# A change to a kernel

A Trainium2 kernel in Tile. Each change is traced through the code before it is run; then its result is given, and at the end why.

## The inputs

From the reference program:

~~~python
kernel_name = 'mk_prb_d1_jaxref_r4_515a58'
~~~

The reference program's inputs, by name, type and shape:

~~~text
L0_attn_hidden_states: float32 [1, 2048, 512]
L0_attn_w_qkv: float32 [1536, 512]
L0_attn_w_o: float32 [512, 512]
L0_ffn_gate_W_packed: int32 [4096, 256]
L0_ffn_gate_scales: float32 [4096, 16]
L0_ffn_up_W_packed: int32 [4096, 256]
L0_ffn_up_scales: float32 [4096, 16]
L0_ffn_down_W_packed: int32 [512, 2048]
L0_ffn_down_scales: float32 [512, 128]
~~~

## The kernel

This version passes the check below.

~~~python
import math
from contextlib import ExitStack
import concourse.bass as bass
import concourse.tile as tile
from concourse import mybir
from concourse._compat import with_exitstack
from concourse.masks import make_causal_mask, make_identity
F16 = mybir.dt.float16
BF16 = mybir.dt.bfloat16
F32 = mybir.dt.float32
F32R = mybir.dt.float32r
I32 = mybir.dt.int32
AF = mybir.ActivationFunctionType
ALU = mybir.AluOpType
AX = mybir.AxisListType
PSUM = bass.MemoryType.PSUM
P = 128
S = 2048
H = 512
HEADS = 16
D = H // HEADS
NT = S // P
TB = 512
NTB = S // TB
NK = H // P
NOG = H // P
NP = HEADS // 2
FF = 4096
GN = 512
NG = FF // GN
NC = GN // P
EPS = 1e-5
MASKED = -3.0e38
GELU_A = math.sqrt(0.044715)
GELU_B = 0.7978845608028654
SPLIT = 2.0**-12
HIGH = 0xFFFFF000 - (1 << 32)
HIGH_SCALE = (1.0 + SPLIT) / 4.0
MIXED_SCALE = -0.25 / SPLIT
STEPS = NTB * (NTB + 1) * 2
@with_exitstack
def block_kernel(
    ctx: ExitStack,
    tc: tile.TileContext,
    x: bass.AP,
    w_qk: bass.AP,
    w_v: bass.AP,
    w_o: bass.AP,
    packed: bass.AP,
    scales: bass.AP,
    out: bass.AP,
):
    nc = tc.nc
    const = ctx.enter_context(tc.tile_pool(name="const", bufs=1))
    ident = const.tile([P, P], F32, tag="ident", name="ident")
    make_identity(nc, ident)
    mask_qk = const.tile([P, P], F32, tag="mask_qk", name="mask_qk")
    make_causal_mask(nc, mask_qk, mask_val=MASKED)
    ident_h = const.tile([P, P], BF16, tag="ident_h", name="ident_h")
    nc.vector.tensor_copy(ident_h, ident)
    ones_h = const.tile([P, P], BF16, tag="ones_h", name="ones_h")
    nc.vector.memset(ones_h, 1.0)
    ones = const.tile([P, D], F32, tag="ones", name="ones")
    nc.vector.memset(ones, 1.0)
    late = ctx.enter_context(tc.tile_pool(name="late", bufs=1, side="right"))
    aT = [
        [late.tile([P, TB], F32, tag=f"aT{og}_{b}", name=f"aT{og}_{b}") for b in range(NTB)]
        for og in range(NOG)
    ]
    norm_stack = ExitStack()
    norm = norm_stack.enter_context(tc.tile_pool(name="norm", bufs=1, side="right"))
    xnT = [norm.tile([P, NK, TB], F32, tag=f"xnT{b}", name=f"xnT{b}") for b in range(NTB)]
    with (
        tc.manual_schedule(),
        tc.tile_pool(name="small", bufs=4) as small,
        tc.tile_pool(name="wa", bufs=2) as wa,
        tc.tile_pool(name="vals", bufs=1) as vals,
        tc.tile_pool(name="qk", bufs=8) as qkp,
        tc.tile_pool(name="tops", bufs=4) as topsp,
        tc.tile_pool(name="neg", bufs=6) as negp,
        tc.tile_pool(name="probs", bufs=4) as probs,
        tc.tile_pool(name="sums", bufs=5) as sump,
        tc.tile_pool(name="clip", bufs=4) as clipp,
        tc.tile_pool(name="ps_s", bufs=3, space=PSUM) as ps_s,
        tc.tile_pool(name="ps_t", bufs=3, space=PSUM) as ps_t,
        tc.tile_pool(name="ps_1", bufs=1, space=PSUM) as ps_1,
        tc.tile_pool(name="ps_av", bufs=1, space=PSUM) as ps_av,
    ):
        v = [vals.tile([P, 4, H], F32, tag=f"v{b}", name=f"v{b}") for b in range(NTB)]
        parts = [vals.tile([P, 4, P], BF16, tag=f"parts{i}", name=f"parts{i}") for i in range(4)]
        for i in range(4):
            nc.gpsimd.memset(parts[i], 0.0)
        def load_qk(og):
            w = wa.tile([P, NK, 2, P], F32, tag="wqk", name=f"wqk{og}")
            nc.sync.dma_start(out=w, in_=w_qk[og].rearrange("p (k a o) -> p k a o", k=NK, a=2))
            return w
        qT, kT = {}, {}
        def project(og, b, which):
            w = wqk[og]
            ps = ps_1.tile([P, TB], F32, tag="ps1", name=f"ps_qk{og}_{b}_{which}")
            for k in range(NK):
                nc.tensor.matmul(
                    ps,
                    lhsT=w[:, k, which, :],
                    rhs=xnT[b][:, k, :],
                    start=(k == 0),
                    stop=(k == NK - 1),
                )
            t = qkp.tile([P, TB], F32, tag=f"qk{which}", name=f"qk{which}_{og}_{b}")
            (qT, kT)[which][og, b] = t
            if which == 0:
                nc.scalar.activation(t, ps, AF.Copy, scale=1.0 / math.sqrt(D))
            else:
                nc.scalar.copy(t, ps)
        items = [(p, qb) for p in range(NP) for qb in range(NTB)]
        units = []
        for p, qb in items:
            units += [(p, qb, i, c) for i in range(4) for c in range(qb)]
            units += [(p, qb, i, qb) for i in reversed(range(4))]
        steps = [(p, qb, kt) for p, qb in items for kt in range(4 * qb + 4)]
        left = {(p, qb): 4 * (qb + 1) for p, qb in items}
        tops, negs = {}, {}
        def rows_of(p, h):
            j = 2 * (p % 2) + h
            return slice(D * j, D * (j + 1))
        def score_rows(n):
            p, qb, i, c = units[n]
            w = TB if c < qb else (i + 1) * P
            tiles = []
            for h in range(2):
                rows = rows_of(p, h)
                ps = ps_s.tile([P, TB], F32, tag="s", name=f"ps_s{n}_{h}")
                nc.tensor.matmul(
                    ps[:, :w],
                    lhsT=qT[p // 2, qb][rows, i * P : (i + 1) * P],
                    rhs=kT[p // 2, c][rows, :w],
                    start=True,
                    stop=True,
                )
                tiles.append(ps)
            return tiles
        def maxima(n, tiles):
            p, qb, i, c = units[n]
            if (p, qb) not in tops:
                tops[p, qb] = topsp.tile([P, 4, 2, NTB], F32, tag="tops", name=f"tops{p}_{qb}")
            w = TB if c < qb else (i + 1) * P
            for h, ps in enumerate(tiles):
                if c == qb:
                    diag = ps[:, w - P : w]
                    nc.vector.tensor_tensor(diag, diag, mask_qk, ALU.add)
                nc.vector.tensor_reduce(tops[p, qb][:, i, h, c : c + 1], ps[:, :w], AX.X, ALU.max)
            left[p, qb] -= 1
            if left[p, qb] == 0:
                split(n, p, qb)
        due = []
        def split(n, p, qb):
            negm = negp.tile([P, 4, 2], F32, tag="negm", name=f"negm{p}_{qb}")
            nc.vector.tensor_reduce(
                negm, tops[p, qb][:, :, :, : qb + 1], AX.X, ALU.max, negate=True
            )
            buf = parts[2 * (p % 2) + len(negs) % 2]
            part = buf.rearrange("p i (h w) -> p i h w", h=4)[:, :, 2 * (p % 2) : 2 * (p % 2) + 2]
            copy = buf.rearrange("p i (h w) -> p i h w", h=4)[:, :, :2] if p == NP - 1 else None
            for j in range(3):
                nc.gpsimd.tensor_copy(part[:, :, :, j], negm)
                if copy is not None:
                    nc.gpsimd.tensor_copy(copy[:, :, :, j], part[:, :, :, j])
                if j < 2:
                    nc.gpsimd.tensor_tensor(negm, negm, part[:, :, :, j], ALU.subtract)
            due.append((n + 3, p, qb, buf))
        def rows_from_parts():
            _, p, qb, buf = due.pop(0)
            pt = ps_1.tile([P, TB], BF16, tag="ps1", name=f"pm{p}_{qb}")
            for i in range(4):
                nc.tensor.transpose(pt[:, i * P : (i + 1) * P], buf[:, i, :], ident_h)
            negs[p, qb] = negp.tile([P, TB], BF16, tag="neg", name=f"neg{p}_{qb}")
            nc.scalar.copy(negs[p, qb], pt)
        def copy_last():
            for b in range(NTB):
                for t, src in ((qT, qT[NOG - 1, b]), (kT, kT[NOG - 1, b])):
                    which = "01"[t is kT]
                    t[NOG, b] = qkp.tile([P, TB], F32, tag=f"qk{which}", name=f"qk{which}c{b}")
                    nc.sync.dma_start(out=t[NOG, b][:64], in_=src[64:])
        def score_cols(n, other=False):
            p, qb, kt = steps[n]
            c0 = max(0, kt - 4 * qb) * P
            tiles = []
            og, pool = (NOG, ps_s) if other else (p // 2, ps_t)
            for h in range(2):
                rows = rows_of(0 if other else p, h)
                ps = pool.tile([P, TB], F32, tag="s" if other else "t", name=f"ps_t{n}_{h}")
                nc.tensor.matmul(
                    ps[:, c0:],
                    lhsT=kT[og, kt // 4][rows, (kt % 4) * P : (kt % 4 + 1) * P],
                    rhs=qT[og, qb][rows, c0:],
                    start=True,
                    stop=False,
                )
                tiles.append(ps)
            return tiles
        def subtract(n, tiles, other=False):
            p, qb, kt = steps[n]
            c0 = max(0, kt - 4 * qb) * P
            for h, ps in enumerate(tiles):
                first = rows_of(0 if other else p, h).start
                rows = slice(first, first + 3)
                nc.tensor.matmul(
                    ps[:, c0:],
                    lhsT=ones_h[rows, :],
                    rhs=negs[p, qb][rows, c0:],
                    start=False,
                    stop=True,
                )
        def exponentials(n, tiles):
            p, qb, kt = steps[n]
            c0 = max(0, kt - 4 * qb) * P
            prob = probs.tile([P, 2, TB], F32, tag="prob", name=f"prob{n}")
            if kt < 4 * qb:
                for h, ps in enumerate(tiles):
                    nc.scalar.activation(prob[:, h, :], ps, AF.Exp)
                return prob
            for h, ps in enumerate(tiles):
                clip = clipp.tile([P, P], F32, tag="clip", name=f"clip{n}_{h}")
                nc.scalar.activation(clip, ps[:, c0 : c0 + P], AF.Relu, scale=-1.0)
                if c0 + P < TB:
                    nc.scalar.activation(prob[:, h, c0 + P :], ps[:, c0 + P :], AF.Exp)
                nc.scalar.activation(prob[:, h, c0 : c0 + P], clip, AF.Exp, scale=-1.0)
            diag = prob[:, :, c0 : c0 + P]
            nc.gpsimd.affine_select(
                out=diag,
                in_=diag,
                compare_op=ALU.is_ge,
                fill=0.0,
                base=0,
                pattern=[[0, 2], [1, P]],
                channel_multiplier=-1,
            )
            return prob
        avs, sums = {}, {}
        def attend(n, prob):
            p, qb, kt = steps[n]
            if kt == 0:
                avs[p, qb] = ps_av.tile([P, TB], F32, tag="av", name=f"av{p}_{qb}")
            av = avs[p, qb]
            c0 = max(0, kt - 4 * qb) * P
            for h in range(4):
                head = 2 * p + h % 2
                nc.tensor.matmul(
                    av[D * h : D * (h + 1), c0:],
                    lhsT=v[kt // 4][:, kt % 4, D * head : D * (head + 1)] if h < 2 else ones,
                    rhs=prob[:, h % 2, c0:],
                    start=(kt == 0),
                    stop=(kt == 4 * qb + 3),
                )
            if kt == 4 * qb + 3:
                og, half = p // 2, slice(64 * (p % 2), 64 * (p % 2 + 1))
                if p % 2 == 0:
                    sums[og, qb] = sump.tile([P, TB], F32, tag="sums", name=f"sums{og}_{qb}")
                nc.scalar.copy(aT[og][qb][half], av[:64])
                nc.vector.tensor_copy(sums[og, qb][half], av[64:])
                if p % 2 == 1:
                    invert.extend((og, qb, i) for i in range(4))
        invert = []
        def normalize_attention():
            og, qb, i = invert.pop(0)
            part = sums[og, qb][:, i * P : (i + 1) * P]
            nc.vector.reciprocal(part, part)
            dst = aT[og][qb][:, i * P : (i + 1) * P]
            nc.gpsimd.tensor_tensor(dst, dst, part, ALU.mult)
        wqk = {0: None}
        with (
            tc.tile_pool(name="x", bufs=1) as xp,
            tc.tile_pool(name="xn", bufs=2) as xnp,
        ):
            xs = []
            for t in range(NT):
                xt = xp.tile([P, H], F32, tag=f"x{t % 8}", name=f"x{t}")
                nc.sync.dma_start(out=xt, in_=x[t * P : (t + 1) * P, :])
                xs.append(xt)
                if t == 3:
                    wqk[0] = load_qk(0)
                    wv = xp.tile([P, NK, H], F32, tag="wv", name="wv")
                    nc.sync.dma_start(out=wv, in_=w_v.rearrange("p (k o) -> p k o", k=NK))
            wqk[1] = load_qk(1)
            mvs, rstds = {}, {}
            def statistics(b):
                mv = small.tile([P, 4, 2], F32, tag="mv", name=f"mv{b}")
                for i in range(4):
                    st = small.tile([P, 6], F32, tag="st", name=f"st{b}_{i}")
                    nc.vector.bn_stats(st, xs[4 * b + i])
                    nc.vector.bn_aggr(mv[:, i, :], st)
                ve = small.tile([P, 4], F32, tag="ve", name=f"ve{b}")
                nc.vector.tensor_scalar(ve, mv[:, :, 1], EPS, None, ALU.add)
                sd = small.tile([P, 4], F32, tag="sd", name=f"sd{b}")
                nc.scalar.activation(sd, ve, AF.Sqrt)
                q = small.tile([P, 4], F32, tag="q", name=f"q{b}")
                nc.vector.reciprocal(q, sd)
                nc.vector.tensor_tensor(q, q, ve, ALU.mult)
                nc.vector.tensor_tensor(q, q, sd, ALU.add)
                nc.vector.tensor_scalar(q, q, 0.5, None, ALU.mult)
                rstd = small.tile([P, 4], F32, tag="rstd", name=f"rstd{b}")
                nc.vector.reciprocal(rstd, q)
                mvs[b], rstds[b] = mv, rstd
            def normalize(b, i):
                xn = xnp.tile([P, NK, 8, 16], F32, tag="xn", name=f"xn{b}_{i}")
                nc.vector.tensor_scalar(
                    xn,
                    xs[4 * b + i].rearrange("p (b r k) -> p k r b", b=16, r=8),
                    mvs[b][:, i, 0:1],
                    rstds[b][:, i : i + 1],
                    ALU.subtract,
                    ALU.mult,
                )
                pt = ps_t.tile([P, TB], F32, tag="t", name=f"ptx{b}_{i}")
                for k in range(NK):
                    nc.tensor.transpose(
                        pt[:, k * P : (k + 1) * P], xn[:, k].rearrange("p r b -> p (r b)"), ident
                    )
                nc.scalar.copy(
                    xnT[b][:, :, i * P : (i + 1) * P],
                    pt.rearrange("p (k t) -> p k t", k=NK),
                )
            def project_values(t):
                ps = ps_av.tile([P, H], F32, tag="av", name=f"ps_v{t}")
                for k in range(NK):
                    nc.tensor.matmul(
                        ps,
                        lhsT=xnT[t // 4][:, k, (t % 4) * P : (t % 4 + 1) * P],
                        rhs=wv[:, k, :],
                        start=(k == 0),
                        stop=(k == NK - 1),
                    )
                nc.scalar.copy(v[t // 4][:, t % 4, :], ps)
            statistics(0)
            for i in range(4):
                normalize(0, i)
            done = 0
            for b in range(NTB):
                if b + 1 < NTB:
                    statistics(b + 1)
                project(0, b, 0)
                if b + 1 < NTB:
                    normalize(b + 1, 0)
                project(0, b, 1)
                for i in range(4):
                    if i > 0 and b + 1 < NTB:
                        normalize(b + 1, i)
                    for n in range(done, done + b + 1):
                        if due and n >= due[0][0]:
                            rows_from_parts()
                        ps = score_rows(n)
                        if n == done:
                            project_values(4 * b + i)
                        maxima(n, ps)
                    done += b + 1
        pending = []
        last = len(steps) - STEPS
        for n, (p, qb, kt) in enumerate(steps[:last]):
            og, own = p // 2, n % (2 * STEPS)
            if due and n + STEPS >= due[0][0]:
                rows_from_parts()
            ps = score_cols(n)
            ps_max = score_rows(n + STEPS)
            subtract(n, ps)
            if len(pending) == 2:
                attend(*pending.pop(0))
            prob = exponentials(n, ps)
            maxima(n + STEPS, ps_max)
            pending.append((n, prob))
            if invert and kt < 4 * qb:
                normalize_attention()
            if og + 1 < NOG and own % 4 == 0 and 4 <= own <= 32:
                project(og + 1, own // 8 if own % 8 else own // 8 - 1, (own // 4) % 2)
            if own == 36 and og + 2 < NOG:
                wqk[og + 2] = load_qk(og + 2)
            if n == last - STEPS:
                copy_last()
        while due:
            rows_from_parts()
        for n in range(last, len(steps), 2):
            two = [score_cols(n), score_cols(n + 1, other=True)]
            subtract(n, two[0])
            subtract(n + 1, two[1], other=True)
            for _ in range(2):
                attend(*pending.pop(0))
            for i in range(2):
                pending.append((n + i, exponentials(n + i, two[i])))
            if invert:
                normalize_attention()
        while pending:
            attend(*pending.pop(0))
        while invert:
            normalize_attention()
    lmp = ctx.enter_context(tc.tile_pool(name="lm", bufs=1, reuse_waits="tile"))
    accp = ctx.enter_context(tc.tile_pool(name="acc", bufs=1, reuse_waits="tile"))
    gup = ctx.enter_context(tc.tile_pool(name="gu", bufs=4, reuse_waits="tile"))
    wdp = ctx.enter_context(tc.tile_pool(name="wd", bufs=1, reuse_waits="tile"))
    stage = ctx.enter_context(tc.tile_pool(name="stage", bufs=2, reuse_waits="tile"))
    tp = ctx.enter_context(tc.tile_pool(name="deq", bufs=2, reuse_waits="tile"))
    ps_f = ctx.enter_context(tc.tile_pool(name="ps_f", bufs=8, space=PSUM))
    def bank(name):
        return ps_f.tile([P, TB], F32, tag="f", name=name)
    W = 2 * P
    def load_words(g, m, j):
        words = packed[g].rearrange("p (m c n) -> p m c n", m=3, c=2)[:, m]
        scale = scales[g].rearrange("b (m n) -> b m n", m=3)[:, m]
        pk = stage.tile([P, W], I32, tag="pk", name=f"pk{g}_{m}_{j}")
        if m < 2:
            cols = slice(j * P, (j + 1) * P)
            nc.sync.dma_start(out=pk.rearrange("p (c n) -> p c n", c=2), in_=words[:, :, cols])
        else:
            cols = slice((j % 2) * W, (j % 2 + 1) * W)
            nc.sync.dma_start(out=pk, in_=words[:, j // 2, cols])
        n = cols.stop - cols.start
        sc = stage.tile([P, W], F32, tag="sc", name=f"sc{g}_{m}_{j}")
        for r in range(8):
            nc.sync.dma_start(out=sc[16 * r : 16 * (r + 1), :n], in_=scale[:, cols])
        return pk, sc
    def decode(key, pk):
        code = tp.tile([P, W], I32, tag="code", name=f"code{key}")
        nc.vector.tensor_scalar(code, pk, 0xFF, None, ALU.bitwise_and)
        spread = tp.tile([P, W], I32, tag="spread", name=f"spread{key}")
        nc.vector.scalar_tensor_tensor(
            spread, code, 12, code, ALU.logical_shift_left, ALU.bitwise_or
        )
        y = tp.tile([P, W], I32, tag="code", name=f"y{key}")
        nc.vector.tensor_scalar(
            y, spread, 9, 0x0E000E00, ALU.logical_shift_left, ALU.bitwise_and
        )
        nc.vector.tensor_scalar(y, y, 0x40004000, None, ALU.bitwise_or)
        nc.vector.tensor_scalar(
            spread, spread, 12, 0x80008000 - (1 << 32), ALU.logical_shift_left, ALU.bitwise_and
        )
        y16 = y.bitcast(F16)
        mag = tp.tile([P, W], I32, tag="mag", name=f"mag{key}")
        mag16 = mag.bitcast(F16)
        nc.vector.tensor_scalar(mag16, y16, 4.0, -4.0, ALU.min, ALU.add)
        nc.vector.tensor_tensor(mag16, mag16, y16, ALU.add)
        nc.vector.tensor_tensor(mag, mag, spread, ALU.bitwise_or)
        return mag16.rearrange("p (n nib) -> p nib n", nib=2)
    def gate_or_up(g, m, j, staged):
        key = f"{g}_{m}_{j}"
        pk, sc = staged
        codes = decode(key, pk)
        w = tp.tile([P, NK, P], F32, tag="w", name=f"w{key}")
        for c in range(2):
            for nib in range(2):
                nc.gpsimd.tensor_tensor(
                    w[:, 2 * c + nib], codes[:, nib, c * P : (c + 1) * P], sc[:, :P], ALU.mult
                )
        yield
        parts = gup.tile([P, 3, NK, P], F32R, tag="gu", name=f"gu{key}")
        high = tp.tile([P, NK, P], F32, tag="high", name=f"high{key}")
        nc.vector.tensor_scalar(high.bitcast(I32), w.bitcast(I32), HIGH, None, ALU.bitwise_and)
        nc.gpsimd.tensor_tensor(parts[:, 1], w, high, ALU.subtract)
        nc.scalar.copy(parts[:, 0], high)
        nc.scalar.activation(parts[:, 2], high, AF.Copy, scale=SPLIT)
        nc.gpsimd.tensor_tensor(
            parts[:, 2], parts[:, 2].bitcast(F32), parts[:, 1].bitcast(F32), ALU.subtract
        )
        gu[g, m, j] = parts
    def down_piece(g, j, staged):
        pk, sc = staged
        codes = decode(f"{g}_2_{j}", pk)
        cols = slice((j % 2) * W, (j % 2 + 1) * W)
        for nib in range(2):
            c = 2 * (j // 2) + nib
            if j % 2 == 0:
                wd[g, c] = wdp.tile([P, H], F32, tag=f"wd{nib}", name=f"wd{g}_{c}")
            nc.gpsimd.tensor_tensor(wd[g, c][:, cols], codes[:, nib], sc, ALU.mult)
    gu, wd = {}, {}
    pieces = []
    for g in range(NG):
        for j in range(0, NC, 2):
            pieces += [(g, 0, j), (g, 1, j), (g, 0, j + 1), (g, 1, j + 1), (g, 2, j), (g, 2, j + 1)]
    staged = []
    def fetch():
        if pieces:
            staged.append((pieces[0], load_words(*pieces.pop(0))))
    def start_piece():
        if not staged:
            return None
        (g, m, j), words = staged.pop(0)
        rest = None
        if m < 2:
            rest = gate_or_up(g, m, j, words)
            next(rest)
        else:
            down_piece(g, j, words)
        fetch()
        return rest
    def end_piece(rest):
        if rest is not None:
            for _ in rest:
                pass
    lm = [lmp.tile([P, 2, NK, TB], F32R, tag=f"lm{b}", name=f"lm{b}") for b in range(NTB)]
    xh = {}
    def token_rest(b, k):
        x, low, mixed = xnT[b][:, k], lm[b][:, 0, k], lm[b][:, 1, k]
        high = tp.tile([P, TB], F32, tag="high", name=f"highx{b}_{k}")
        nc.vector.tensor_scalar(high.bitcast(I32), x.bitcast(I32), HIGH, None, ALU.bitwise_and)
        nc.gpsimd.tensor_tensor(low, x, high, ALU.subtract)
        yield
        nc.vector.scalar_tensor_tensor(
            mixed, high, SPLIT, low.bitcast(F32), ALU.mult, ALU.subtract
        )
        nc.scalar.activation(low, low.bitcast(F32), AF.Copy, scale=1.0 / SPLIT)
    def token_high(b, k):
        xh[b, k] = late.tile([P, TB], F32R, tag=f"aT{k}_{b}", name=f"xh{b}_{k}")
        nc.vector.scalar_tensor_tensor(
            xh[b, k], lm[b][:, 0, k].bitcast(F32), -SPLIT, xnT[b][:, k], ALU.mult, ALU.add
        )
    with tc.manual_schedule():
        wo = []
        for og in range(0, NOG, 2):
            t = gup.tile([P, 3, NK, P], F32, tag="gu", name=f"wo{og}")
            for i in range(2):
                wo.append(t[:, i].rearrange("p k o -> p (k o)"))
                nc.sync.dma_start(out=wo[og + i], in_=w_o[og + i])
        acc = [accp.tile([P, H], F32, tag=f"acc{t}", name=f"acc{t}") for t in range(NT)]
        for t in range(NT):
            nc.sync.dma_start(out=acc[t], in_=x[t * P : (t + 1) * P, :])
            if t in (1, 3):
                fetch()
        rest, tokens = None, None
        for t in range(NT):
            po = bank(f"po{t}")
            for og in range(NOG):
                nc.tensor.matmul(
                    po,
                    lhsT=aT[og][t // 4][:, (t % 4) * P : (t % 4 + 1) * P],
                    rhs=wo[og],
                    start=(og == 0),
                    stop=(og == NOG - 1),
                )
            nc.vector.tensor_tensor(acc[t], acc[t], po, ALU.add)
            end_piece(tokens)
            tokens = token_rest(t // 4, t % 4)
            next(tokens)
            if t >= 4:
                token_high(t // 4 - 1, t % 4)
            if t in (4, 6):
                rest = start_piece()
            elif t in (5, 7):
                end_piece(rest)
        end_piece(tokens)
        for k in range(NK):
            token_high(NTB - 1, k)
        norm_stack.close()
        ip = ctx.enter_context(
            tc.tile_pool(name="inter", bufs=10, side="right", reuse_waits="tile")
        )
        ep = ctx.enter_context(tc.tile_pool(name="elem", bufs=2, side="right", reuse_waits="tile"))
        def combine(ps, dst, name):
            t = ep.tile([P, TB], F32, tag="t", name=f"t{name}")
            nc.scalar.activation(t, ps[0], AF.Copy, scale=HIGH_SCALE)
            nc.vector.scalar_tensor_tensor(dst, ps[1], MIXED_SCALE, t, ALU.mult, ALU.add)
        def products(g, m, j, b):
            ps = [bank(f"gu{g}_{m}_{j}_{b}_{i}") for i in range(2)]
            parts = gu[g, m, j]
            for k in range(NK):
                for dst, i, mov, start, stop in (
                    (ps[0], 0, xh[b, k], k == 0, False),
                    (ps[0], 1, lm[b][:, 0, k], False, k == NK - 1),
                    (ps[1], 2, lm[b][:, 1, k], k == 0, k == NK - 1),
                ):
                    nc.tensor.matmul(dst, lhsT=parts[:, i, k], rhs=mov, start=start, stop=stop)
            return ps
        inters = {}
        def gate_and_up(g, j, b):
            name = f"{g}_{j}_{b}"
            ps = products(g, 0, j, b)
            gate = ep.tile([P, TB], F32, tag="gate", name=f"gate{name}")
            combine(ps, gate, f"g{name}")
            e = ep.tile([P, TB], F32, tag="e", name=f"e{name}")
            nc.scalar.activation(e, gate, AF.Square, scale=GELU_A)
            nc.vector.scalar_tensor_tensor(e, e, 1.0, gate, ALU.add, ALU.mult)
            nc.scalar.activation(e, e, AF.Tanh, scale=GELU_B)
            ps = products(g, 1, j, b)
            nc.vector.scalar_tensor_tensor(gate, e, 1.0, gate, ALU.add, ALU.mult)
            inter = ip.tile([P, TB], F32, tag="inter", name=f"inter{name}")
            combine(ps, inter, f"u{name}")
            inters[g, j, b] = inter
            return inter, gate
        def down(g, j, b):
            for i in range(4):
                t = 4 * b + i
                po = bank(f"pd{g}_{j}_{t}")
                for c in (j - 1, j):
                    nc.tensor.matmul(
                        po,
                        lhsT=inters[g, c, b][:, i * P : (i + 1) * P],
                        rhs=wd[g, c],
                        start=(c == j - 1),
                        stop=(c == j),
                    )
                nc.vector.scalar_tensor_tensor(acc[t], po, 0.25, acc[t], ALU.mult, ALU.add)
                if (g, j) == (NG - 1, NC - 1):
                    nc.sync.dma_start(out=out[t * P : (t + 1) * P, :], in_=acc[t])
        held = []
        begin = {0: 2, 2: 1, 3: 1, 5: 2}
        end = (1, 2, 6, 7)
        rests = []
        for g in range(NG):
            for j in range(NC):
                for b in range(NTB):
                    slot = (NTB * j + b) % (2 * NTB)
                    inter, gate = gate_and_up(g, j, b)
                    if slot in (5, 6, 7, 0) and held:
                        down(*held.pop(0))
                    nc.vector.scalar_tensor_tensor(
                        inter, gate, 0.5, inter, ALU.mult, ALU.mult
                    )
                    if j % 2 == 1:
                        held.append((g, j, b))
                    if slot in end and rests:
                        end_piece(rests.pop(0))
                    for _ in range(begin.get(slot, 0)):
                        rest = start_piece()
                        if rest is not None:
                            rests.append(rest)
        while held:
            down(*held.pop(0))
def _arranged(a):
    import numpy as np
    x = np.asarray(a["L0_attn_hidden_states"]).reshape(S, H)
    w = np.asarray(a["L0_attn_w_qkv"])
    w_qk = w[: 2 * H].reshape(2, NOG, P, 16, 8, 4)
    w_qk = w_qk.transpose(1, 4, 3, 5, 0, 2).reshape(NOG, P, NK * 2 * P)
    w_v = w[2 * H :].reshape(H, 16, 8, 4).transpose(2, 1, 3, 0).reshape(P, NK * H)
    w_o = np.asarray(a["L0_attn_w_o"]).T.reshape(NOG, P, H)
    def wide(w):
        w = np.asarray(w).reshape(NG, 16, 8, 4, 16, 8, 2)
        return w.transpose(0, 5, 4, 6, 3, 2, 1).reshape(NG, P, 2 * GN)
    def wide_scales(s):
        return np.asarray(s).reshape(NG, 16, 8, 4, 16).transpose(0, 4, 3, 2, 1).reshape(NG, 16, GN)
    wd = np.asarray(a["L0_ffn_down_W_packed"]).reshape(H, NG, 16, 8, 2)
    wd = wd.transpose(1, 3, 2, 4, 0).reshape(NG, P, 2 * H)
    sd = np.asarray(a["L0_ffn_down_scales"]).reshape(H, NG, 16).transpose(1, 2, 0)
    packed = np.concatenate(
        [wide(a["L0_ffn_gate_W_packed"]), wide(a["L0_ffn_up_W_packed"]), wd], axis=2
    )
    scales = np.concatenate(
        [wide_scales(a["L0_ffn_gate_scales"]), wide_scales(a["L0_ffn_up_scales"]), sd], axis=2
    )
    named = {
        "x": x, "w_qk": w_qk, "w_v": w_v, "w_o": w_o, "packed": packed, "scales": scales
    }
    return {n: np.ascontiguousarray(v) for n, v in named.items()}
def kernel(**inputs):
    import concourse.bacc as bacc
    from concourse.bass_utils import run_bass_kernel_spmd
    arrays = _arranged(inputs)
    nc = bacc.Bacc("TRN2", target_bir_lowering=False, num_devices=1, dynamic_dma_scratch_size=1024)
    args = [
        nc.dram_tensor(n, v.shape, mybir.dt.from_np(v.dtype), kind="ExternalInput").ap()
        for n, v in arrays.items()
    ]
    out = nc.dram_tensor("out", (S, H), F32, kind="ExternalOutput").ap()
    with tile.TileContext(nc) as tc:
        block_kernel(tc, *args, out)
    r = run_bass_kernel_spmd(nc, [arrays], core_ids=[0])
    return r.results[0]["out"].reshape(1, S, H)
~~~

## The check

Each version is built for the chip and then run in the instruction-level simulator with its race detector on. The run must end, and the outputs must be finite and agree with the reference within bounds. A version can fail by a data race, a semaphore race, a deadlock, NaN or inf, wrong values, a read of memory that it has not written, or a refusal by the build. The simulator fills memory that was never written with NaN and refuses most reads of bytes that still belong to an earlier tile. Tile gives a tile its slot at its first write; tiles of one tag take their slots in the order in which the code first writes them, while other ready work may be reordered; a deadlock over slots is found when the kernel is built.

## Change 1, to the kernel above

~~~diff
--- before.py
+++ after.py
@@ -393,10 +393,10 @@
             normalize_attention()
     lmp = ctx.enter_context(tc.tile_pool(name="lm", bufs=1, reuse_waits="tile"))
     accp = ctx.enter_context(tc.tile_pool(name="acc", bufs=1, reuse_waits="tile"))
+    wdp = ctx.enter_context(tc.tile_pool(name="wd", bufs=2, reuse_waits="tile"))
+    stage = ctx.enter_context(tc.tile_pool(name="stage", bufs=3, reuse_waits="tile"))
+    tp = ctx.enter_context(tc.tile_pool(name="deq", bufs=2, reuse_waits="tile"))
     gup = ctx.enter_context(tc.tile_pool(name="gu", bufs=4, reuse_waits="tile"))
-    wdp = ctx.enter_context(tc.tile_pool(name="wd", bufs=1, reuse_waits="tile"))
-    stage = ctx.enter_context(tc.tile_pool(name="stage", bufs=2, reuse_waits="tile"))
-    tp = ctx.enter_context(tc.tile_pool(name="deq", bufs=2, reuse_waits="tile"))
     ps_f = ctx.enter_context(tc.tile_pool(name="ps_f", bufs=8, space=PSUM))
     def bank(name):
         return ps_f.tile([P, TB], F32, tag="f", name=name)
@@ -416,85 +416,124 @@
         for r in range(8):
             nc.sync.dma_start(out=sc[16 * r : 16 * (r + 1), :n], in_=scale[:, cols])
         return pk, sc
-    def decode(key, pk):
+    gu, wd = {}, {}
+    def piece(g, m, j, staged):
+        key = f"{g}_{m}_{j}"
+        pk, sc = staged
         code = tp.tile([P, W], I32, tag="code", name=f"code{key}")
         nc.vector.tensor_scalar(code, pk, 0xFF, None, ALU.bitwise_and)
+        yield 0.29
         spread = tp.tile([P, W], I32, tag="spread", name=f"spread{key}")
         nc.vector.scalar_tensor_tensor(
             spread, code, 12, code, ALU.logical_shift_left, ALU.bitwise_or
         )
+        yield 0.43
         y = tp.tile([P, W], I32, tag="code", name=f"y{key}")
         nc.vector.tensor_scalar(
             y, spread, 9, 0x0E000E00, ALU.logical_shift_left, ALU.bitwise_and
         )
+        yield 0.29
         nc.vector.tensor_scalar(y, y, 0x40004000, None, ALU.bitwise_or)
+        yield 0.29
         nc.vector.tensor_scalar(
             spread, spread, 12, 0x80008000 - (1 << 32), ALU.logical_shift_left, ALU.bitwise_and
         )
+        yield 0.29
         y16 = y.bitcast(F16)
         mag = tp.tile([P, W], I32, tag="mag", name=f"mag{key}")
         mag16 = mag.bitcast(F16)
         nc.vector.tensor_scalar(mag16, y16, 4.0, -4.0, ALU.min, ALU.add)
+        yield 0.29
         nc.vector.tensor_tensor(mag16, mag16, y16, ALU.add)
+        yield 0.43
         nc.vector.tensor_tensor(mag, mag, spread, ALU.bitwise_or)
-        return mag16.rearrange("p (n nib) -> p nib n", nib=2)
-    def gate_or_up(g, m, j, staged):
-        key = f"{g}_{m}_{j}"
-        pk, sc = staged
-        codes = decode(key, pk)
+        if m == 2:
+            cols = slice((j % 2) * W, (j % 2 + 1) * W)
+            for nib in range(2):
+                c = 2 * (j // 2) + nib
+                if (g, c) not in wd:
+                    wd[g, c] = wdp.tile([P, H], F32, tag=f"wd{nib}", name=f"wd{g}_{c}")
+                codes = mag16.rearrange("p (n nib) -> p nib n", nib=2)[:, nib]
+                nc.gpsimd.tensor_tensor(wd[g, c][:, cols], codes, sc, ALU.mult)
+            yield 0.43
+            return
         w = tp.tile([P, NK, P], F32, tag="w", name=f"w{key}")
         for c in range(2):
-            for nib in range(2):
-                nc.gpsimd.tensor_tensor(
-                    w[:, 2 * c + nib], codes[:, nib, c * P : (c + 1) * P], sc[:, :P], ALU.mult
-                )
-        yield
+            nc.gpsimd.tensor_tensor(
+                w[:, 2 * c : 2 * c + 2],
+                mag16.rearrange("p (c n nib) -> p c nib n", c=2, nib=2)[:, c],
+                sc[:, :P].unsqueeze(1).to_broadcast([P, 2, P]),
+                ALU.mult,
+            )
+        yield 0.43
+        yield None
         parts = gup.tile([P, 3, NK, P], F32R, tag="gu", name=f"gu{key}")
         high = tp.tile([P, NK, P], F32, tag="high", name=f"high{key}")
         nc.vector.tensor_scalar(high.bitcast(I32), w.bitcast(I32), HIGH, None, ALU.bitwise_and)
         nc.gpsimd.tensor_tensor(parts[:, 1], w, high, ALU.subtract)
+        nc.scalar.activation(parts[:, 2], high, AF.Copy, scale=SPLIT)
         nc.scalar.copy(parts[:, 0], high)
-        nc.scalar.activation(parts[:, 2], high, AF.Copy, scale=SPLIT)
         nc.gpsimd.tensor_tensor(
             parts[:, 2], parts[:, 2].bitcast(F32), parts[:, 1].bitcast(F32), ALU.subtract
         )
         gu[g, m, j] = parts
-    def down_piece(g, j, staged):
-        pk, sc = staged
-        codes = decode(f"{g}_2_{j}", pk)
-        cols = slice((j % 2) * W, (j % 2 + 1) * W)
-        for nib in range(2):
-            c = 2 * (j // 2) + nib
-            if j % 2 == 0:
-                wd[g, c] = wdp.tile([P, H], F32, tag=f"wd{nib}", name=f"wd{g}_{c}")
-            nc.gpsimd.tensor_tensor(wd[g, c][:, cols], codes[:, nib], sc, ALU.mult)
-    gu, wd = {}, {}
-    pieces = []
+        yield 0.43
+    pieces = [(0, 0, 0), (0, 1, 0), (0, 2, 0)]
     for g in range(NG):
         for j in range(0, NC, 2):
-            pieces += [(g, 0, j), (g, 1, j), (g, 0, j + 1), (g, 1, j + 1), (g, 2, j), (g, 2, j + 1)]
+            pieces += [(g, 0, j + 1), (g, 1, j + 1), (g, 2, j + 1)]
+            h, i = (g, j + 2) if j + 2 < NC else (g + 1, 0)
+            if h < NG:
+                pieces += [(h, 0, i), (h, 1, i), (h, 2, i)]
     staged = []
     def fetch():
         if pieces:
             staged.append((pieces[0], load_words(*pieces.pop(0))))
-    def start_piece():
-        if not staged:
-            return None
-        (g, m, j), words = staged.pop(0)
+    def weights():
         rest = None
-        if m < 2:
-            rest = gate_or_up(g, m, j, words)
-            next(rest)
-        else:
-            down_piece(g, j, words)
-        fetch()
-        return rest
-    def end_piece(rest):
+        while staged:
+            (g, m, j), words = staged.pop(0)
+            ops = piece(g, m, j, words)
+            for i, cost in enumerate(ops):
+                if cost is None:
+                    break
+                yield cost, None
+                if i == 3 and rest is not None:
+                    yield from ((c, r) for c, r in zip(rest[0], (rest[1],)))
+                    rest = None
+            else:
+                ops = None
+            fetch()
+            if ops is not None:
+                rest = (ops, (g, m, j))
+            else:
+                yield 0.0, (g, m, j)
+        if rest is not None:
+            yield from ((c, rest[1]) for c in rest[0])
+    work = weights()
+    budget = [0.0]
+    made = set()
+    def advance(us):
+        budget[0] = min(budget[0] + us, us + 0.4)
+        while budget[0] > 0:
+            cost, done = next(work, (None, None))
+            if cost is None:
+                return
+            budget[0] -= cost
+            if done is not None:
+                made.add(done)
+    def need(*keys):
+        while not all(k in made for k in keys):
+            cost, done = next(work)
+            budget[0] -= cost
+            if done is not None:
+                made.add(done)
+    lm = [lmp.tile([P, 2, NK, TB], F32R, tag=f"lm{b}", name=f"lm{b}") for b in range(NTB)]
+    xh = {}
+    def end(rest):
         if rest is not None:
             for _ in rest:
                 pass
-    lm = [lmp.tile([P, 2, NK, TB], F32R, tag=f"lm{b}", name=f"lm{b}") for b in range(NTB)]
-    xh = {}
     def token_rest(b, k):
         x, low, mixed = xnT[b][:, k], lm[b][:, 0, k], lm[b][:, 1, k]
         high = tp.tile([P, TB], F32, tag="high", name=f"highx{b}_{k}")
@@ -520,9 +559,9 @@
         acc = [accp.tile([P, H], F32, tag=f"acc{t}", name=f"acc{t}") for t in range(NT)]
         for t in range(NT):
             nc.sync.dma_start(out=acc[t], in_=x[t * P : (t + 1) * P, :])
-            if t in (1, 3):
+            if t in (1, 2, 3):
                 fetch()
-        rest, tokens = None, None
+        tokens = None
         for t in range(NT):
             po = bank(f"po{t}")
             for og in range(NOG):
@@ -534,16 +573,15 @@
                     stop=(og == NOG - 1),
                 )
             nc.vector.tensor_tensor(acc[t], acc[t], po, ALU.add)
-            end_piece(tokens)
+            end(tokens)
             tokens = token_rest(t // 4, t % 4)
             next(tokens)
             if t >= 4:
                 token_high(t // 4 - 1, t % 4)
-            if t in (4, 6):
-                rest = start_piece()
-            elif t in (5, 7):
-                end_piece(rest)
-        end_piece(tokens)
+            if t >= 3:
+                advance(0.9)
+        need((0, 0, 0), (0, 1, 0))
+        end(tokens)
         for k in range(NK):
             token_high(NTB - 1, k)
         norm_stack.close()
@@ -569,58 +607,59 @@
         inters = {}
         def gate_and_up(g, j, b):
             name = f"{g}_{j}_{b}"
+            need((g, 0, j), (g, 1, j))
             ps = products(g, 0, j, b)
+            down()
             gate = ep.tile([P, TB], F32, tag="gate", name=f"gate{name}")
             combine(ps, gate, f"g{name}")
             e = ep.tile([P, TB], F32, tag="e", name=f"e{name}")
             nc.scalar.activation(e, gate, AF.Square, scale=GELU_A)
+            advance(0.5)
             nc.vector.scalar_tensor_tensor(e, e, 1.0, gate, ALU.add, ALU.mult)
             nc.scalar.activation(e, e, AF.Tanh, scale=GELU_B)
+            add()
             ps = products(g, 1, j, b)
+            down()
             nc.vector.scalar_tensor_tensor(gate, e, 1.0, gate, ALU.add, ALU.mult)
+            advance(1.0)
             inter = ip.tile([P, TB], F32, tag="inter", name=f"inter{name}")
             combine(ps, inter, f"u{name}")
+            nc.vector.scalar_tensor_tensor(inter, gate, 0.5, inter, ALU.mult, ALU.mult)
             inters[g, j, b] = inter
-            return inter, gate
-        def down(g, j, b):
-            for i in range(4):
-                t = 4 * b + i
-                po = bank(f"pd{g}_{j}_{t}")
-                for c in (j - 1, j):
-                    nc.tensor.matmul(
-                        po,
-                        lhsT=inters[g, c, b][:, i * P : (i + 1) * P],
-                        rhs=wd[g, c],
-                        start=(c == j - 1),
-                        stop=(c == j),
-                    )
-                nc.vector.scalar_tensor_tensor(acc[t], po, 0.25, acc[t], ALU.mult, ALU.add)
-                if (g, j) == (NG - 1, NC - 1):
-                    nc.sync.dma_start(out=out[t * P : (t + 1) * P, :], in_=acc[t])
-        held = []
-        begin = {0: 2, 2: 1, 3: 1, 5: 2}
-        end = (1, 2, 6, 7)
-        rests = []
+            if j % 2 == 1:
+                downs.extend((g, j, 4 * b + i) for i in range(4))
+            add()
+            advance(1.7)
+        downs, adds = [], []
+        def down():
+            if not downs:
+                return
+            g, j, t = downs.pop(0)
+            need((g, 2, j - 1), (g, 2, j))
+            po = bank(f"pd{g}_{j}_{t}")
+            for c in (j - 1, j):
+                nc.tensor.matmul(
+                    po,
+                    lhsT=inters[g, c, t // 4][:, (t % 4) * P : (t % 4 + 1) * P],
+                    rhs=wd[g, c],
+                    start=(c == j - 1),
+                    stop=(c == j),
+                )
+            adds.append((g, j, t, po))
+        def add():
+            if not adds:
+                return
+            g, j, t, po = adds.pop(0)
+            nc.vector.scalar_tensor_tensor(acc[t], po, 0.25, acc[t], ALU.mult, ALU.add)
+            if (g, j) == (NG - 1, NC - 1):
+                nc.sync.dma_start(out=out[t * P : (t + 1) * P, :], in_=acc[t])
         for g in range(NG):
             for j in range(NC):
                 for b in range(NTB):
-                    slot = (NTB * j + b) % (2 * NTB)
-                    inter, gate = gate_and_up(g, j, b)
-                    if slot in (5, 6, 7, 0) and held:
-                        down(*held.pop(0))
-                    nc.vector.scalar_tensor_tensor(
-                        inter, gate, 0.5, inter, ALU.mult, ALU.mult
-                    )
-                    if j % 2 == 1:
-                        held.append((g, j, b))
-                    if slot in end and rests:
-                        end_piece(rests.pop(0))
-                    for _ in range(begin.get(slot, 0)):
-                        rest = start_piece()
-                        if rest is not None:
-                            rests.append(rest)
-        while held:
-            down(*held.pop(0))
+                    gate_and_up(g, j, b)
+        while downs:
+            down()
+            add()
 def _arranged(a):
     import numpy as np
     x = np.asarray(a["L0_attn_hidden_states"]).reshape(S, H)
~~~

### Trace

**Step 1. Hunks in order.**
- Pools: `wd` goes from 1 to 2 bufs and `stage` from 2 to 3. `gu` (4 bufs) moves after `deq`.
- `decode`, `gate_or_up` and `down_piece` become one generator `piece`, yielding costs between its ops. The two nib multiplies merge into one with a broadcast `sc`.
- `parts[:, 2]` is now written before `parts[:, 0]` on the scalar engine.
- `pieces` is reordered to (0,j), (1,j), (2,j) for each j.
- `weights`, `advance`, `need`, `budget` and `made` replace `start_piece` and `end_piece`.
- Projection loop: three fetches, `advance(0.9)` from t=3, then one `need`.
- `gate_and_up` calls `need`, `down`, `add` and `advance` (0.5, 1.0, 1.7). `down` is now one token tile per call, with PSUM tag `f`.

**Step 2. Space.** After attention, on the left: lm 64, acc 32, wd 2·2·2=8, stage 3·(1+1)=6, deq 2·(1+1+1+2+2)=14 and gu 4·6=24 KiB, making 148. Constants add about 1.6. On the right: late 32, plus norm 32 or inter 20 with elem 12. The total is about 213.6 KiB. The Trainium skill gives 224 KiB per partition less a 16 KiB descriptor scratch. The kernel sets `dynamic_dma_scratch_size=1024`, so about 223 KiB remain if that setting sizes the scratch. A small doubt stays, since 213.6 exceeds the default 208.

**Step 3. Generator mechanics.** Does breaking on `None` lose the rest of a piece? `break` leaves `ops` referenced by `rest`, so it stays open. At `i == 3` of the next piece, `zip(rest[0], (rest[1],))` pulls the rest once. It creates `parts`, issues its five ops, sets `gu[g, m, j]`, then yields `(0.43, key)`. The second pull finds the generator ended. For m == 2 the `else` branch yields `0.0, (g, m, j)`. Every key is reported, and the last piece is (7,2,3), so nothing is left over.

**Step 4. Piece order and stage slots.** `pieces` starts with j=0. Then g=0, j=0 appends j=1 and j=2; j=2 appends j=3 and (1,·,0). That makes 96 pieces, each once. Three are fetched at first. A later `fetch()` runs only after the popped piece has issued its reads of `pk` and `sc`, so the three stage slots rotate with no forward wait.

**Step 5. Operands.** `mag16.rearrange("p (c n nib) -> p c nib n")[:, c]` is [128, 2, 128], as is the broadcast `sc`, and the output `w[:, 2c:2c+2]` matches. All are in SBUF, which GpSimd may use. The index 2c+nib is as before. `parts[:, 2]` is written by the scalar engine before the closing subtract reads it.

**Step 6. Cost of the work.** Up to the multiply, a piece yields 0.29·5 + 0.43·2 = 2.31, then 0.43, so 2.74. Each m<2 piece adds 0.43 inside its successor, after the successor's first four yields (1.30). One j group costs 3·2.74 + 0.86 = 9.08. Let J = 4g+j. The `gu` tile of (m=0, J) is first written at work position 9.08J + 2.74 + 1.30 = 9.08J + 4.04. The m=1 tile comes at 9.08J + 7.21.

**Step 7. Supply of budget.** `advance` sets `min(budget[0] + us, us + 0.4)`. The loop always leaves the budget at or below zero while work remains, so the cap never bites. The projection loop calls it for t=3..15, 13 times, giving 11.7. Each `gate_and_up` gives 0.5+1.0+1.7 = 3.2, so 12.8 per J. Supply at the start of call (J, b) is 11.7 + 12.8J + 3.2b. Demand is 9.08 per J and supply 12.8, so the weights gain 3.72 per J. Does anything in `advance` stop at a full pool? It tests only `budget[0] > 0` and `cost is None`. Nothing does.

**Step 8. The `gu` slots, first trips.** The tag's tiles in order are wo0, wo2, (J0,m0), (J0,m1), (J1,m0), (J1,m1), and so on, in four slots. During the projection loop supply reaches 11.7. The J1 m0 tile needs position 13.12, so it does not come before the last `wo` matmul. The (J2,m0) tile comes at 22.2 and needs (J0,m0) free. That tile's last read is the gate product of call (0,3), which starts at supply 21.3. The order holds, by 0.9.

**Step 9. `gu`, J=3.** (J3,m0) comes at 31.28. Call (1,2) starts at 30.9 and reaches 31.4 after `advance(0.5)`, so the tile is written there in code order. It needs (J1,m0), which call (1,3) still reads. Is this already a cycle? GpSimd waits on `nc.gpsimd.tensor_tensor(parts[:, 1], ...)`, and the scalar engine on `nc.scalar.activation(parts[:, 2], ...)`. TensorE may still issue up(1,2), a down and gate(1,3), since the earlier banks were already emptied. This forward wait might resolve.

**Step 10. `gu`, J=4.** (J4,m0) comes at 40.36. Call (2,0) starts at 37.3, and 37.3+0.5+1.0+1.7 = 40.5, so it is emitted in the last `advance(1.7)` of call (2,0). It needs (J2,m0), last read by the gate product of call (2,3). The scalar engine stops at `parts[:, 2]`, and behind it in its queue is the gate `combine` of (2,1). The Trainium skill states that ScalarE's queue is strict FIFO. TensorE needs gate(2,1) 2 banks, a down 1, up(2,1) 2, a down 1 and gate(2,2) 2, eight in all. Then up(2,2) needs a bank that only the blocked `combine` can free. Gate(2,3) sits behind that, so the slot is never released. The cycle is closed.

**Step 11. Does the drift ever ease?** Total work is 32·9.08 = 290.6, and supply passes that after about 87 of the 128 calls. Tiles for J=31 would be written near J=21, with four slots for two J's. `need` only pulls work forward and never holds it back. The code as printed cannot keep to four slots.

**Step 12. Remaining places.** The `wd` tags hold two pairs; the pair for J=4 waits for the downs of J=1 and drifts in the same way. `down()` calls `need` before reading `wd`, and `inters` are complete before `downs.extend`. No unwritten read is seen. The final `while downs` loop pairs each `down` with an `add`.

**Step 13. Weighing.** The slot cycle at J=4 follows from fixed counts, whatever the timing, and a cycle over slots is found at build. The space question in step 2 is the only earlier candidate and probably closes. The forecast is a deadlock on tag `gu`.

Verdict before the run: it deadlocks (chance of passing: 4 in 100).

### Result

The version deadlocked.

~~~text
DeadlockException: Deadlock detected!
Tile gu1_0_0_9801 (needed by I-9804, InstTensorTensor from kernel.py::473) is waiting for a slot of tag 'gu' of pool 'gu' (bufs=4); all of that tag's slots are held by gu0_0_2_9370, gu0_0_3_9583, gu0_1_2_9445, gu0_1_3_9666.
Tile sc1_1_1_9868 (needed by I-9869, InstDMACopy from kernel.py::417) is waiting for a slot of tag 'sc' of pool 'stage' (bufs=3); all of that tag's slots are held by sc1_0_1_9785, sc1_1_0_9627, sc1_2_0_9709.
Tile pd0_1_10_9905 (needed by I-9906, InstMatmult from kernel.py::641) is waiting for a slot of tag 'f' of pool 'ps_f' (bufs=8); all of that tag's slots are held by gu0_0_2_1_0_9808, gu0_0_2_1_1_9809, gu0_0_2_2_0_9891, gu0_0_2_2_1_9892, gu0_1_2_1_0_9835, gu0_1_2_1_1_9836, pd0_1_8_9822, pd0_1_9_9849.
If the tiles on a line above must be live at the same time, raise bufs= for their tag or give some of them another tag.
  line 699, in kernel: with tile.TileContext(nc) as tc:
~~~

## Trying a fix

Step 10 found it: `gu1_0_0` is its (J4,m0), waiting on slots held by `gu0_0_2`, `gu0_0_3`, `gu0_1_2` and `gu0_1_3`. The `sc` and `f` lines follow from it. `advance` needs a ceiling tied to the consumer's position, which also bounds `wd`.

~~~diff
--- before.py
+++ after.py
@@ -513,8 +513,9 @@
     work = weights()
     budget = [0.0]
+    limit = [3]
     made = set()
     def advance(us):
         budget[0] = min(budget[0] + us, us + 0.4)
-        while budget[0] > 0:
+        while budget[0] > 0 and len(made) < limit[0]:
             cost, done = next(work, (None, None))
             if cost is None:
@@ -608,4 +609,5 @@
         def gate_and_up(g, j, b):
             name = f"{g}_{j}_{b}"
+            limit[0] = 3 * (NC * g + j + 2)
             need((g, 0, j), (g, 1, j))
             ps = products(g, 0, j, b)
~~~

Each J reports three keys, so `advance` stops after group J+1, whose `gu` slots only need products of J-1, already emitted. The projection loop stops after J0, beside the two `wo` tiles. A pair of `wd` tiles returns after its downs end in call (J-1,0), before the even J's third piece. `inter` peaks at six of ten. The limit adds no memory. What remains is the 213.6 KiB total and wrong values that the deadlock may have hidden. Chance of passing: 88 in 100.

The patched version passed the check.

The pass confirms that, with weight work capped at group J+1, the build finds no slot cycle, and that the 213.6 KiB layout and the values hold; it was not run on a chip. The limit cures the fault. It gives up run-ahead beyond J+1, including decode work that needs no `gu` slot, and any unspent budget above the cap in `advance`. The bound on `wd` was not tested alone.

## Why change 1 failed

A tile waits for a slot of its tag, so the last reads of the older tile must be able to run without any work that stands behind the new write in an engine's queue. The message shows the slot rule; `tc.manual_schedule()` here keeps the scalar engine's instructions in the order written. Before the change, `begin` and `end` fixed six pieces to every eight calls, two J, so production could not outrun use.

On a chip. The build stops while the instructions are being ordered, so no program exists and nothing reaches a chip.

The trace in hindsight. Steps 6, 7 and 10 decided it: the recounted 9.08, 12.8, 40.36 and 40.5 hold.

Step 10 is false at "Then up(2,2) needs a bank": a `down()` follows gate (2,2) first, so the ninth bank is wanted by `pd0_1_10`. The cycle is unchanged.

The first result settles step 9, since J=3's tiles obtained their slots. The pass of the patched version settles step 2: the total fits.

The `wd` drift of step 12 was not run to its own failure. In the patched version `limit` keeps J=4's pieces out until J=3, and J=1's last downs fall in call (3,0), before J=4's third piece.

To carry over. When a change paces producers by a time budget instead of a fixed table, compare supply with demand per loop trip and find each tile that is written before the last reader of its slot is issued. Then check whether that reader needs anything, such as a freed PSUM bank, from work queued behind the write; if it does not, the wait can resolve, as at J=3.
